# A change to a kernel

A Trainium2 kernel in raw Bass. Each change is traced through the code before it is run; then its result is given, and at the end why.

## The inputs

The reference program's inputs, by name, type and shape:

~~~text
x: float32 [3125, 256]
src: int32 [50000]
dst: int32 [50000]
edge_weight: float32 [50000]
L0_gnn_fc_w: float32 [3, 256, 256]
L0_gnn_fc_b: float32 [3, 256]
L0_gnn_ch_w: float32 [3, 4, 64, 64]
L0_gnn_ch_b: float32 [3, 4, 64]
L0_gnn_mlp_w: float32 [256, 768]
L0_gnn_mlp_b: float32 [256]
L1_gnn_theta_w: float32 [256, 256]
L1_gnn_theta_b: float32 [256]
L1_gnn_phi_w: float32 [256, 256]
L1_gnn_phi_b: float32 [256]
L2_gnn_W: float32 [256, 256]
L2_gnn_a_left: float32 [8, 32]
L2_gnn_a_right: float32 [8, 32]
L3_gnn_thetas: float32 [3, 256, 256]
L3_gnn_phis: float32 [3, 256, 256]
L3_gnn_gammas: float32 [3, 256]
L3_gnn_betas: float32 [3, 256]
~~~

## The kernel

This version passes the check below. Parts that the changes do not touch are left out, as marked.

~~~python
import concourse.bass as bass
from concourse import mybir
from contextlib import ExitStack, contextmanager
F32 = mybir.dt.float32
BF16 = mybir.dt.bfloat16
F16 = mybir.dt.float16
I32 = mybir.dt.int32
ALU = mybir.AluOpType
ACT = mybir.ActivationFunctionType
AX = mybir.AxisListType
ds = bass.ds
P = 128
N = 3125
E = 50000
D = 256
NT = (N + P - 1) // P
NP = NT * P
LAST = N - (NT - 1) * P
GT = 4
NG = -(-E // (P * GT))
SETS = 6
DEEP = 2 * SETS
ET = NG * GT
EP = ET * P
CHAIN = ET
# ... lines 26 to 28 left out
HEADS = 8
TW = D + HEADS
RW = D + 2 * HEADS
# ... lines 32 to 36 left out
LAYERS = 3
# ... lines 38 to 42 left out
        self.eng, self.sem, self.n, self.turn, self.per, self.at = eng, sem, 0, 0, 0, 0
# ... lines 44 to 61 left out
        self.turn, self.per, self.n = 0, 0, start + turns * per
# ... lines 63 to 78 left out
class Gathered:
    def __init__(self, sem):
        self.sem, self.before = sem, 0
    def arrived(self, eng, dmas):
        eng.wait_ge(self.sem, dmas * 16 + self.before)
    def close(self, dmas):
        self.before += 16 * dmas
class Stage:
# ... lines 87 to 89 left out
    def sem(self, name):
        self.sems.append(self.stack.enter_context(self.nc.semaphore(f"{self.name}_{name}")))
        return self.sems[-1]
# ... lines 93 to 96 left out
        before, Stage.used = Stage.used, sorted(s.num for s in self.sems)
# ... lines 98 to 109 left out
def build(nc, a, out):
    top = ExitStack()
    Stage.used = []
    with top:
# ... lines 114 to 118 left out
        def carve(base, *wanted):
            at, made = 0, []
            for shape, dt in wanted:
                n = 1
                for k in shape:
                    n *= k
                words = n if dt in (F32, I32) else -(-n // 2)
                v = base[:, at:at + words]
                if dt != F32:
                    v = v.bitcast(dt)
                names = "abcd"[:len(shape)]
                if len(shape) > 1:
                    v = v.rearrange(f"p ({' '.join(names)}) -> p {' '.join(names)}", **dict(zip(names, shape)))
                made.append(v)
                at += words
            assert at <= base.shape[1], (at, base.shape)
            return made
        X = sb("X", [P, NT, D])
        ARENA = sb("ARENA", [P, NT * 3 * RW])
        AGW_BASE = ARENA[:, 0:NT * RW]
        AGW = AGW_BASE.rearrange("p (t d) -> p t d", d=RW)
        AGG = AGW[:, :, 0:D]
        C = ARENA[:, NT * RW:NT * 2 * RW].rearrange("p (t d) -> p t d", d=RW)
        YBASE = ARENA[:, NT * 2 * RW:NT * 3 * RW]
# ... lines 143 to 153 left out
        HB = 14
# ... lines 155 to 163 left out
        NST, LOWE = sb("NST", [P, ET]), sb("LOWE", [P, ET])
# ... lines 165 to 170 left out
        before = sb("before", [P, P])
# ... lines 172 to 174 left out
        GW = sb("GW", [P, LAYERS, 2, D])
        GB = sb("GB", [P, LAYERS, D])
        TURNED = sb("TURNED", [P, (3 * LAYERS + 3) * 2 * D])
        MW, TH1, DF1, W2, TH3, DF3 = carve(TURNED, ((LAYERS, 2, D), F32), *[((2, D), F32)] * 3, *[((LAYERS, 2, D), F32)] * 2)
# ... lines 179 to 183 left out
        SRCI, BYSRC = sb("SRCI", [P, ET], I32), sb("BYSRC", [P, ET], I32)
# ... lines 185 to 214 left out
        def setup():
            whole, part = E // CHAIN, E % CHAIN
# ... lines 217 to 227 left out
            steps = ET // HB
            half = steps // 2
            u = NODE_UNROLL
            with Stage(nc, "set") as st:
# ... lines 232 to 234 left out
                (zeroed, filled, prev_in, padded, blank, src_in, dst_in, w_in, gcn_in, x_in, rest_in, cast_dst,
                 hot_sem, made, held, summed, wide, gw_made, gw_moved, chain,
                 spread_sem, picked, rooted, masks, xturned, xt, product, scaled, done, stored, row_stored) = (st.sem(n) for n in names)
# ... lines 238 to 242 left out
                def _(eng):
# ... lines 244 to 261 left out
                    eng.memset(misc[0:1, 0:RW], 0.0).then_inc(zeroed, 1)
                    eng.memset(low_sent, LOW).then_inc(zeroed, 1)
                    eng.wait_ge(zeroed, 8)
                    eng.memset(sent[0:1, D + HEADS:RW], LOW).then_inc(zeroed, 1)
# ... lines 266 to 271 left out
                def _(eng):
                    def edges(columns, flat, sem):
                        eng.dma_start(columns[0:whole, :], flat[0:whole * CHAIN].rearrange("(p t) -> p t", t=CHAIN)).then_inc(sem, 16)
                        eng.dma_start(columns[whole:whole + 1, 0:part], flat[whole * CHAIN:E].rearrange("(o t) -> o t", o=1)).then_inc(sem, 16)
# ... lines 276 to 309 left out
                    for k in range(NT // u):
                        eng.wait_ge(done, (k + 1) * u)
                        eng.dma_start(T[k * u * P:(k + 1) * u * P, :].rearrange("(t p) d -> p t d", p=P),
                                      AGG[:, k * u:(k + 1) * u, :]).then_inc(stored, 16)
# ... lines 314 to 318 left out
                def _(eng):
# ... lines 320 to 359 left out
                    def multiply(t, slot, _):
                        eng.wait_ge(xt, t + 1)
                        if t < 4:
                            eng.wait_ge(held, steps + 2)
                            eng.wait_ge(gw_moved, 2 * LAYERS)
                        else:
                            eng.wait_ge(scaled, t - 3)
                        for k in range(2):
                            last = eng.matmul(wide_ps[:, t % 4, 0:D], XT[:, slot, k * P:(k + 1) * P], GW[:, 0, k, :],
                                              start=k == 0, stop=k == 1)
                        last.then_inc(product, 1)
                    pipelined(NT, u, eng, (turn, 2), (multiply, 0), flat=True)
                @block.vector
                def _(eng):
                    c = Count(eng, chain)
                    eng.memset(SRCI[pads, part:ET], N).then_inc(padded, 1)
                    eng.memset(dst_i[pads, part:ET], N).then_inc(padded, 1)
                    eng.memset(WE[pads, part:ET], 0.0).then_inc(padded, 1)
# ... lines 378 to 406 left out
                    eng.wait_ge(summed, steps + 1)
# ... lines 408 to 437 left out
                def _(eng):
                    eng.wait_ge(dst_in, 32)
                    eng.wait_ge(padded, 4)
                    eng.activation(DSTF[:, :], dst_i, ACT.Copy).then_inc(cast_dst, 1)
                    eng.sem_inc(held, 2)
                    def hold(first, turns):
                        with eng.Fori(0, turns) as i:
                            for b in range(2):
                                n = i * 2 + (first + b)
                                eng.wait_ge(made, n + 3)
                                eng.activation(HIST[0:HI, ds(n * HB, HB), :],
                                               wide_ps[0:HI, b, 0:HB * LO].rearrange("p (k l) -> p k l", l=LO), ACT.Copy).then_inc(held, 1)
                    hold(0, half // 2)
                    for l in range(LAYERS):
                        eng.wait_ge(gw_made, 2 * l + 1)
                        eng.activation(GW[:, l], wide_ps[:, 2, :].rearrange("p (k d) -> p k d", k=2), ACT.Copy).then_inc(gw_moved, 1)
                        eng.wait_ge(gw_made, 2 * l + 2)
                        eng.activation(GB[:, l, :], wide_ps[:, 3, 0:D], ACT.Copy).then_inc(gw_moved, 1)
# ... lines 456 to 458 left out
                    def take(t, slot, _):
# ... lines 460 to 462 left out
                        eng.activation(XT[:, slot, :], cols[:, t % 3, 0:D], ACT.Copy).then_inc(xt, 1)
                    def scale(t, slot, _):
# ... lines 465 to 469 left out
                        eng.activation(TMP[:, slot, :], wide_ps[:, t % 4, 0:D], ACT.Copy, scale=norm_out[:, t:t + 1]).then_inc(scaled, 1)
# ... lines 471 to 504 left out
        def mark(eng, first, flag, marked):
            for t in range(NT):
                eng.indirect_dma_start(flag, bass.IndirectOffsetOnAxis(ap=first[:, t:t + 1], axis=0),
                                       ones[:, 0:1], None, bounds_check=EP - 1, oob_is_err=False).then_inc(marked.sem, 16)
        def numbers_and_weights_beside(st, name):
            names = ("dhot", "dmade", "raw_in", "ph3_in", "ready", "wmade", "wmoved", "chain", "summed", "above", "spread",
                     "picked", "rooted", "over", "reached")
            (dhot, dmade, raw_in, ph3_in, ready, wmade, wmoved, chain, summed, above, spread_sem,
             picked, rooted, over, reached) = (st.sem(f"side_{n}") for n in names)
# ... lines 514 to 525 left out
            steps = NT // u
# ... lines 527 to 556 left out
            def on_vector(eng):
# ... lines 558 to 573 left out
                def chains(n, w, i):
# ... lines 575 to 585 left out
                    if i == steps:
                        eng.wait_ge(over, done + steps)
# ... lines 588 to 598 left out
                    if i == steps + 2:
                        eng.wait_ge(over, done + steps + 1)
# ... lines 601 to 653 left out
            def on_tensor(eng):
                def extras(g, q, turn):
# ... lines 656 to 670 left out
                    if chain_step(g) is not None:
# ... lines 672 to 680 left out
                        if i == steps + 1:
                            eng.wait_ge(reached, done + steps + 1)
# ... lines 683 to 696 left out
            def on_scalar(eng):
                def extras(g, q, turn):
                    j = turn_of(g - 1)
                    if j is not None:
                        eng.wait_ge(wmade, j + 1)
                        eng.activation(turns[j][1], wp[:, :].rearrange("p (k d) -> p k d", k=2), ACT.Copy).then_inc(wmoved, 1)
# ... lines 703 to 707 left out
        RANKS = ET // RB // 2
        def rank_beside(layer):
            first = (layer - 1) * RANKS
            steps = RANKS
            def beside(st, name):
                names = ("hot", "flipped", "taken", "met", "passed", "ranked")
                hot, flipped, taken, met, passed, ranked = (st.sem(n) for n in names)
# ... lines 715 to 718 left out
                def at(phase, fn):
# ... lines 720 to 723 left out
                def on_vector(eng):
                    eng.sem_inc(ranked, 2)
                    def one_hots(k, b):
# ... lines 727 to 729 left out
                    def places(k, b):
# ... lines 731 to 739 left out
                        eng.tensor_tensor(pos[:, ds((k + first) * RB, RB)], rank[:, 1, :], rank[:, 0, :], ALU.subtract).then_inc(ranked, 1)
# ... lines 741 to 761 left out
                def on_scalar(eng):
                    eng.sem_inc(taken, 1)
                    def take(k, b):
# ... lines 765 to 768 left out
                        eng.activation(rank_tf[0:HI, b, :], turned_hot[0:HI, 0, :], ACT.Copy).then_inc(taken, 1)
# ... lines 770 to 772 left out
        def order_beside(st, name):
            payload, placed, opened, summed, digits_chain = (st.sem(n) for n in ("payload", "placed", "opened", "summed", "digits"))
# ... lines 775 to 781 left out
            def on_vector(eng):
# ... lines 783 to 788 left out
                def one_hots(g, q, turn):
# ... lines 790 to 839 left out
        def node_products(name, stage, w1, out1, w2=None, out2=None, gather=None, table=None, table2=None, scatter=None, marks=None,
# ... lines 841 to 843 left out
            with Stage(nc, name) as st:
                names = ("staged", "turned", "xt", "made", "moved", "done", "chain", "passed", "stored", "selected", "crossed", "mended",
                         "ends_turned", "carried")
                staged, turned, xt, made, moved, done, chain, passed, stored, selected, crossed, mended, ends_turned, carried = (st.sem(n) for n in names)
                got = gathered[0:NT // u]
                if norm is not None:
                    added, aggregated, rooted, factors, apart = (
                        st.sem(n) for n in ("added", "aggregated", "rooted", "factors", "apart"))
# ... lines 852 to 857 left out
                if gather is not None or scatter is not None or marks is not None:
                    @block.gpsimd
                    def _(eng):
                        if gather is not None:
                            rows, index = gather
                            for t in range(NT):
                                got[t % u].arrived(eng, t // u)
                                eng.indirect_dma_start(AGG[:, t, :], None, rows,
                                                       bass.IndirectOffsetOnAxis(ap=index[:, t:t + 1], axis=0)).then_inc(got[t % u].sem, 16)
                        if marks is not None:
                            mark(eng, *marks, scatter_sem)
                        if scatter is not None:
                            source, rows, index = scatter
                            for t in range(NT):
                                eng.wait_ge(done, u + t + 1)
                                eng.indirect_dma_start(rows, bass.IndirectOffsetOnAxis(ap=index[:, t:t + 1], axis=0),
                                                       source[:, t, :], None, bounds_check=EP - 1, oob_is_err=False).then_inc(scatter_sem.sem, 16)
# ... lines 875 to 877 left out
                def _(eng):
# ... lines 879 to 917 left out
                    def ahead(t, slot, turn):
                        if gather is not None:
                            got[slot].arrived(eng, turn + 1)
                            eng.wait_ge(crossed, t + (u + 1))
                            eng.tensor_tensor(tile_of(AGG, t), xps[:, t % 2, 0:D], tile_of(AGG, t), ALU.add).then_inc(mended, 1)
# ... lines 923 to 974 left out
                def _(eng):
                    eng.sem_inc(xt, u)
                    if crossing:
                        eng.wait_ge(ends_turned, 2)
                        eng.activation(CARRY, mps[:, 1, 0:D], ACT.Copy).then_inc(carried, 1)
                    def ahead(t, slot, _):
                        eng.wait_ge(turned, t + (u + 1))
                        eng.wait_ge(made_free, t + 1)
                        eng.activation(C[:, t, 0:D] if keep_turned else XT[:, slot, :], tps[:, t % 2, 0:D], ACT.Copy).then_inc(xt, 1)
# ... lines 984 to 992 left out
                    def keep(t, slot, _):
                        eng.wait_ge(factors, t * 2 + 2)
                        eng.activation(tile_of(X, t), tile_of(X, t), ACT.Identity,
                                       bias=shift[:, slot:slot + 1], scale=factor[:, slot:slot + 1]).then_inc(staged, 1)
# ... lines 997 to 1017 left out
        def stage_gcn(layer):
            def stage(eng, t, slot, chain, staged):
                eng.scalar_tensor_tensor(TMP2[:, slot, :], tile_of(AGG, t), norm_in[:, ds(t, 1)], CHB[:, layer, :],
# ... lines 1021 to 1024 left out
        def gcn_table(layer):
            def out1(eng, t, slot, ps):
                return eng.activation(TMP[:, slot, :], ps, ACT.Copy, scale=norm_out[:, ds(t, 1)])
            def out2(eng, t, slot, ps, done):
                eng.tensor_tensor(tile_of(X, t), ps[:, D:2 * D], tile_of(X, t), ALU.add)
                eng.scalar_tensor_tensor(tile_of(AGG, t), GB[:, layer, :], norm_out[:, ds(t, 1)], TMP[:, slot, :],
                                         ALU.mult, ALU.add).then_inc(done, 1)
            return out1, out2
        def nothing_beside(st, name):
            return {}
        def edge_pass(name, index, ops, mask, weighted, beside=nothing_beside, picks=()):
            op0, op1 = ops
            sets = SETS if weighted or picks else DEEP
            U = 2 * sets
            more, = carve(AGW_BASE, ((SETS * GT, D), F32))
            def slot(g, k):
                at = g % sets * GT + k
# ... lines 1042 to 1048 stand in the diff
                got = gathered[0:sets]
                stored = [st.sem(f"stored{b}") for b in range(OB // 2)]
                moved, linked = (st.sem(n) for n in ("moved", "linked"))
                if weighted:
# ... lines 1053 to 1058 stand in the diff
                flat = side.get("flat", True)
                def beside_on(engine, eng):
                    return side[engine](eng) if engine in side else ([], [])
                block = st.block()
                @block.sync
                def _(eng):
                    def store(g, q, turn):
                        if g % 2:
                            eng.wait_ge(linked, g * GT + (GT + 8))
                            pair = O[:, g % OB - 1:g % OB + 1, :, :].rearrange("p g k d -> p (g k) d")
                            eng.dma_start(PRC[:, (g - 1) * GT:(g + 1) * GT, :], pair).then_inc(stored[g % OB // 2], 16)
                    early, late = beside_on("sync", eng)
                    pipelined(NG, U, eng, *early, (store, 0), *late, flat=flat)
                    for b in range(OB // 2):
                        eng.wait_ge(stored[b], 16 * -(-(NG // 2 - b) // (OB // 2)))
                @block.gpsimd
                def _(eng):
                    for g in range(NG):
                        q = g % sets
                        if g >= sets and weighted:
# ... lines 1079 to 1081 left out
                        for k in range(GT - (g in pick_of)):
                            t = g * GT + k
                            eng.indirect_dma_start(slot(g, k), None, T,
                                                   bass.IndirectOffsetOnAxis(ap=index[:, t:t + 1], axis=0)).then_inc(got[q].sem, 16)
                @block.tensor
                def _(eng):
                    def spread_nodes(i):
                        if i < len(picks):
                            eng.wait_ge(laid, i + 1)
                            if i >= 2:
                                eng.wait_ge(hots, (i - 1) * BITS)
                            eng.matmul(rows_ps[:, i % 2, 0:P], ones[:, :], diag[:, i % 2, :], start=True, stop=True).then_inc(spread, 1)
                    def pick(g, q, turn):
                        if g not in pick_of:
                            return
                        i = pick_of[g]
# ... lines 1098 to 1110 stand in the diff
                    if steps:
                        pipelined(NG, U, eng, *steps, flat=flat)
                    if "tensor_end" in side:
                        side["tensor_end"](eng)
                @block.scalar
                def _(eng):
                    def move(g, q, turn):
                        got[g % sets].arrived(eng, dmas(g))
                        for h in range(2):
                            eng.wait_ge(linked, g * GT + (2 * h + 2))
                            bank = mv[:, 2 * (q % 2) + h, :]
                            for k in range(2):
# ... lines 1123 to 1130 stand in the diff
                def _(eng):
                    eng.sem_inc(linked, 8)
                    def link(g, q, turn):
                        for k in range(GT):
                            if k == 0 and g >= OB and g % 2 == 0:
                                eng.wait_ge(stored[g % OB // 2], g // OB * 16)
                            if not weighted:
                                if k == 0:
                                    got[g % sets].arrived(eng, dmas(g))
                                here = slot(g, k)
                                if k == GT - 1 and g in pick_of:
                                    eng.wait_ge(used, (pick_of[g] + 1) * BITS)
                                    here = made_ps[:, pick_of[g] % 4, 0:D]
# ... lines 1144 to 1153 left out
                    def lay_out(g, q, turn):
                        if g in pick_of:
# ... lines 1156 to 1158 left out
                            eng.tensor_scalar(diag[:, i % 2, :], ident[:, :], node_of[:, g:g + 1], None, ALU.mult).then_inc(laid, 1)
                    def one_hots(g, q, turn):
                        if g in pick_of:
                            i = pick_of[g]
                            eng.wait_ge(spread, i + 1)
                            for c in range(BITS):
                                if i >= 2:
                                    eng.wait_ge(used, (i - 2) * BITS + c + 1)
                                at = slice(c * CH, (c + 1) * CH)
                                eng.tensor_tensor(hot_rows[:, i % 2, at, :], rows_ps[:, i % 2, 0:P].unsqueeze(1).broadcast_to([P, CH, P]),
                                                  key[:, at].unsqueeze(2).broadcast_to([P, CH, P]), ALU.is_equal).then_inc(hots, 1)
                    if picks:
# ... lines 1171 to 1177 stand in the diff
                        side["vector_end"](eng)
            for q in range(sets):
                got[q].close(dmas(NG - 1 - (NG - 1 - q) % sets))
        CT = C[:, :, 0:D].rearrange("p t (k n) -> p t k n", k=2)
        BNS, BMV, BF = sb("BNS", [P, 2, 7, 6]), sb("BMV", [P, 2, 2]), sb("BF", [P, 2, 2])
        def batch_norm(name, layer, gather, w1=None, table=None, out_rows=None):
            u = NODE_UNROLL
            SELS, CARRY, HALVES = carve(GBASE, ((u, P), F32), ((D,), F32), ((2, P), F32))
            with Stage(nc, name) as st:
                names = ("chain", "selected", "crossed", "mended", "ends_turned", "carried", "turned", "evicted", "rooted", "normed",
                         "made", "moved", "stored", "spread", "rooted_rows", "scaled_rows", "done")
                (chain, selected, crossed, mended, ends_turned, carried, turned, evicted, rooted, normed,
                 made, moved, stored, spread, rooted_rows, scaled_rows, done) = (st.sem(n) for n in names)
# ... lines 1191 to 1195 left out
                def _(eng):
                    rows, index = gather
                    for t in range(NT):
                        got[t % u].arrived(eng, t // u)
                        eng.indirect_dma_start(AGG[:, t, :], None, rows,
                                               bass.IndirectOffsetOnAxis(ap=index[:, t:t + 1], axis=0)).then_inc(got[t % u].sem, 16)
                @block.tensor
                def _(eng):
# ... lines 1204 to 1212 left out
                    def turn(t):
# ... lines 1214 to 1217 left out
                        for k in range(2):
                            at = slice(k * P, (k + 1) * P)
                            eng.matmul(tps[:, t % 2, at], AGG[0:n, t, at], ident[0:n, :], start=True, stop=False)
                            last = eng.matmul(tps[:, t % 2, at], C[0:n, t, at], ident[0:n, :], start=False, stop=True)
# ... lines 1222 to 1239 left out
                def _(eng):
                    eng.wait_ge(ends_turned, 2)
                    eng.activation(CARRY, ps[:, 1, 0:D], ACT.Copy).then_inc(carried, 1)
# ... lines 1243 to 1248 left out
                    for c in range(NT // u):
                        for k in range(2):
                            tiles = CT[:, c * u:(c + 1) * u, k, :]
                            eng.activation(tiles, tiles, ACT.Relu, bias=BF[:, k, 1:2], scale=BF[:, k, 0:1]).then_inc(normed, 1)
                    if w1 is None:
                        for c in range(NT // u):
                            at = slice(c * u, (c + 1) * u)
                            eng.wait_ge(spread, c + 1)
                            eng.activation(RST[:, at], RST[:, at], ACT.Sqrt).then_inc(rooted_rows, 1)
                            eng.wait_ge(scaled_rows, c + 1)
                            for t in range(c * u, (c + 1) * u):
                                eng.activation(X[:, t, :], X[:, t, :], ACT.Identity, bias=NMR[:, t:t + 1], scale=RST[:, t:t + 1]).then_inc(done, 1)
                @block.vector
                def _(eng):
# ... lines 1263 to 1295 left out
                    c.link(eng.tensor_tensor(BF[:, :, 1], BETT[:, 2 * layer:2 * layer + 2], BF[:, :, 1], ALU.subtract))
                    eng.sem_inc(rooted, 1)
                    if w1 is not None:
                        for t in range(NT):
                            eng.wait_ge(made, t + 1)
                            eng.tensor_copy(AGG[:, t, :], ps[:, t % 4, 0:D]).then_inc(moved, 1)
                        return
                    def rows_of(k):
# ... lines 1304 to 1313 left out
                        at = slice(k * u, (k + 1) * u)
                        c.link(eng.tensor_scalar(RST[:, at], MV[:, at, 1], EPS, None, ALU.add))
                        eng.sem_inc(spread, 1)
                    def factors_of(k):
                        at = slice(k * u, (k + 1) * u)
                        eng.wait_ge(rooted_rows, k + 1)
                        c.link(eng.reciprocal(RST[:, at], RST[:, at]))
                        c.link(eng.scalar_tensor_tensor(NMR[:, at], MV[:, at, 0], -1.0, RST[:, at], ALU.mult, ALU.mult))
# ... lines 1322 to 1328 left out
                def _(eng):
                    for k in range(NT // u):
                        if w1 is not None:
                            eng.wait_ge(moved, (k + 1) * u)
                            eng.dma_start(table[k * u * P:(k + 1) * u * P, :].rearrange("(t p) d -> p t d", p=P),
                                          AGG[:, k * u:(k + 1) * u, :]).then_inc(stored, 16)
# ... lines 1335 to 1341 left out
            for g in got:
                g.close(u)
        def all_beside(*parts):
            def beside(st, name):
                sides = [part(st, name) for part in parts]
                def steps_on(engine):
                    def steps(eng):
                        lists = [side[engine](eng) for side in sides if engine in side]
                        return [x for early, _ in lists for x in early], [x for _, late in lists for x in late]
                    return steps
# ... lines 1352 to 1364 stand in the diff
                                last = eng.matmul(own[:, g % 2, 0:D], CT[:, g, k, :], w[:, k, :], start=k == 0, stop=k == 1 and bias is None)
                            if bias is not None:
                                last = eng.matmul(own[:, g % 2, 0:D], ones[0:1, :], bias[0:1, :], start=False, stop=True)
# ... lines 1368 to 1375 stand in the diff
                return dict(tensor=on_tensor, scalar=on_scalar)
            return beside
        def copy_to(dst):
            def out1(eng, t, slot, ps):
                return eng.activation(tile_of(dst, t), ps, ACT.Copy)
            return out1
        def flow_l0():
            for l in range(LAYERS):
                edge_pass(f"e{l}", SRCI, (ALU.mult, ALU.add), NST, True, rank_beside(l) if l else numbers_and_weights_beside)
                if l < LAYERS - 1:
                    out1, out2 = gcn_table(l + 1)
                    node_products(f"n{l + 1}", stage_gcn(l), GW[:, l + 1], out1, MW[:, l], out2,
                                  gather=(PR, end_sum), table=(AGG, T), crossing=0)
                else:
                    def out1(eng, t, slot, ps):
                        return eng.activation(TMP[:, slot, :], ps, ACT.Copy)
# ... lines 1392 to 1394 left out
        def flow_l1():
            def add_bias(eng, t):
                return eng.tensor_tensor(tile_of(X, t), tile_of(X, t), MB[:, :], ALU.add)
            node_products("n4", None, DF1, copy_to(AGG), table=(AGG, T), norm=(add_bias,), marks=(first_src, flag_src),
                          keep_turned=True)
            edge_pass("e3", SRCI, (ALU.add, ALU.max), LOWE, False, all_beside(order_beside, own_term_beside(TH1, B1)))
        def attention_pass():
            W1, W2_ = BT + 1, BT + 2
            raw = YBASE[:, 0:ET * HEADS]
            HW = HEADS * W2_
            ER, WL, WM, EM, run, zed, lrelu, score, prob, DEN, low_by, same_by, scaled_row, first_i, er_first = carve(
                AGW_BASE, ((ET + 2, HEADS), F32), ((NB, W2_), F32), ((NB, W2_), F32), ((2, 2, HW), F32), ((HW,), F32),
# ... lines 1407 to 1411 left out
            with Stage(nc, "att") as st:
                got = gathered[0:SETS]
                stored = [st.sem(f"stored{b}") for b in range(OB)]
                names = ("raw_in", "first", "er_in", "flags_in", "masks", "packed", "chain", "scored", "expd", "dens", "rowed", "weighed", "linked",
                         "dens_in", "rescaled", "made")
                (raw_in, first, er_in, flags_in, masks, packed, chain, scored, expd, dens, rowed, weighed, linked,
                 dens_in, rescaled, made) = (st.sem(n) for n in names)
# ... lines 1419 to 1422 left out
                def _(eng):
                    eng.dma_start(raw, ERE.rearrange("(p c) h -> p (c h)", p=P)).then_inc(raw_in, 16)
                    eng.wait_ge(masks, 1)
                    eng.dma_start(LOWE[:, :], flag_src.rearrange("(p c) o -> p (c o)", p=P)).then_inc(flags_in, 16)
# ... lines 1427 to 1432 left out
                    for k in range(OB):
                        eng.wait_ge(stored[k], 16 * -(-(NG - k) // OB))
                @block.gpsimd
                def _(eng):
                    eng.wait_ge(first, 1)
                    eng.indirect_dma_start(er_first, None, ERT, bass.IndirectOffsetOnAxis(ap=first_i, axis=0)).then_inc(er_in, 16)
                    for g in range(NG):
# ... lines 1440 to 1442 left out
                        for k in range(GT):
                            t = g * GT + k
                            eng.indirect_dma_start(G[:, q * GT + k, :], None, T2,
                                                   bass.IndirectOffsetOnAxis(ap=SRCI[:, t:t + 1], axis=0)).then_inc(got[q].sem, 16)
                @block.scalar
                def _(eng):
                    def pack(b, q, turn):
# ... lines 1450 to 1454 left out
                        for window, by in ((WL, low_by[:, q % 2, 0:HW]), (WM, same_by[:, q % 2, :])):
                            eng.activation(heads(by), window[:, ds(b, 1), :].broadcast_to([P, HEADS, W2_]), ACT.Copy)
# ... lines 1457 to 1460 left out
                        eng.activation(heads(EM[:, q % 2, 0])[:, :, 1:W1], rows.rearrange("p t h -> p h t"), ACT.Copy).then_inc(packed, 1)
# ... lines 1462 to 1469 left out
                    def rows_of_block(b, q, turn):
# ... lines 1471 to 1475 left out
                        eng.activation(OA[:, q % 2, :, TW:RW], heads(EM[:, q % 2, 1])[:, :, 1:W1].rearrange("p h t -> p t h"), ACT.Copy).then_inc(rowed, 1)
                    pipelined(NB, U, eng, (pack, 1), (exps, 1), (rows_of_block, 0), flat=True)
                @block.vector
                def _(eng):
# ... lines 1480 to 1500 left out
                    def soft(b, q, turn):
# ... lines 1502 to 1522 left out
                        eng.tensor_tensor(score[:, i], lrelu[:, 0], lrelu[:, 1], ALU.subtract).then_inc(scored, 1)
# ... lines 1524 to 1575 left out
        def attention_nodes(w1, table):
            u = NODE_UNROLL
            ONE = 4 * u
            with Stage(nc, "comb") as st:
# ... lines 1580 to 1582 left out
                (chain, expd, scored, turned, back, maxed, weights, weighted, selected, crossed, filled,
                 weighed, pooled, spread, rooted_rows, scaled_rows, staged, xturned, xt, made, moved, moved_last,
                 stored) = (st.sem(n) for n in names)
# ... lines 1586 to 1605 left out
                def _(eng):
                    for t in range(NT):
                        got = gathered[t // u]
                        eng.indirect_dma_start(YW[:, t, :], None, PA, bass.IndirectOffsetOnAxis(ap=end_sum[:, t:t + 1], axis=0)).then_inc(got.sem, 16)
# ... lines 1610 to 1615 left out
                def _(eng):
                    eng.transpose(t8[H8, 0:P], ENDS_A[:, TW:RW], ident[:, :]).then_inc(turned, 1)
                    eng.wait_ge(maxed, 2)
                    eng.transpose(tk, S8[H8, 1, :], ident[H8, H8]).then_inc(back, 1)
                    eng.wait_ge(weighted, 3)
                    for t in range(NT):
# ... lines 1622 to 1625 left out
                        eng.matmul(across[:, t % 3, TW:RW], SELS[:, t % RING, 1, :], ends[:, TW:RW], start=True, stop=True).then_inc(crossed, 1)
# ... lines 1627 to 1644 left out
                def _(eng):
                    eng.wait_ge(weights, 1)
                    eng.activation(zc[:, 3], zc[:, 2], ACT.Exp).then_inc(weights, 1)
                    for t in range(NT):
                        eng.wait_ge(crossed, t + 1)
                        eng.activation(AGW[:, t, 0:TW], across[:, t % 3, 0:TW], ACT.Copy).then_inc(filled, 1)
                        eng.activation(AGW[:, t, TW:RW], across[:, t % 3, TW:RW], ACT.Identity, bias=ALONE[:, 0, t:t + 1]).then_inc(filled, 1)
# ... lines 1652 to 1657 left out
                    def evict(t):
                        eng.wait_ge(made, t + 1)
                        eng.activation(AGG[:, t, :], mps[:, t % 2, 0:D], ACT.Copy).then_inc(moved, 1)
                    square_roots(0)
                    square_roots(1)
                    for k in range(NT // u):
                        eng.wait_ge(scaled_rows, k + 1)
                        for t in range(k * u, (k + 1) * u):
                            eng.activation(X[:, t, :], X[:, t, :], ACT.Identity, bias=NMR[:, t:t + 1], scale=RST[:, t:t + 1]).then_inc(staged, 1)
                        for t in range(k * u, (k + 1) * u):
                            eng.wait_ge(xturned, t + 1)
                            eng.activation(C[:, t, 0:D], tps[:, t % 2, 0:D], ACT.Copy).then_inc(xt, 1)
# ... lines 1670 to 1674 left out
                def _(eng):
# ... lines 1676 to 1687 left out
                    eng.tensor_tensor(ends[:, 0:D].rearrange("p (h d) -> p h d", h=HEADS), ENDS_A[:, 0:D].rearrange("p (h d) -> p h d", h=HEADS),
                                      zc[:, 3].unsqueeze(2).broadcast_to([P, HEADS, D // HEADS]), ALU.mult).then_inc(weighted, 1)
                    eng.tensor_tensor(ends[:, D:TW], ENDS_A[:, D:TW], zc[:, 3], ALU.mult).then_inc(weighted, 1)
                    eng.tensor_copy(ends[:, TW:RW], tk).then_inc(weighted, 1)
# ... lines 1692 to 1696 left out
                    def scores(k):
# ... lines 1698 to 1707 left out
                        c.link(eng.tensor_tensor(z_[:, :, T], l_[:, :, T], top_[:, T].unsqueeze(1).broadcast_to([P, 3, u, HEADS]), ALU.subtract))
# ... lines 1709 to 1760 left out
                    for t in range(ONE, NT):
                        eng.wait_ge(made, t + 1)
                        eng.tensor_copy(AGG[:, t, :], mps[:, t % 2, 0:D]).then_inc(moved_last, 1)
                @block.sync
                def _(eng):
                    for k in range(NT // u):
# ... lines 1767 to 1770 left out
                        eng.dma_start(table[k * u * P:(k + 1) * u * P, :].rearrange("(t p) d -> p t d", p=P),
                                      AGG[:, k * u:(k + 1) * u, :]).then_inc(stored, 16)
                    eng.wait_ge(stored, NT // u * 16)
            for k in range(NT // u):
                gathered[k].close(u)
        def flow_l2():
            def out2(eng, t, slot, ps, done):
                eng.tensor_copy(tile_of(C[:, :, D:RW], t), ps[:, D:D + 2 * HEADS]).then_inc(done, 1)
            def own_term(eng, t):
                return eng.tensor_tensor(tile_of(AGG, t), tile_of(C[:, :, 0:D], t), tile_of(AGG, t), ALU.add)
            def positive(eng, t):
                return eng.scalar_tensor_tensor(tile_of(X, t), tile_of(AGG, t), 0.0, tile_of(X, t), ALU.max, ALU.add)
            node_products("n5", None, W2, copy_to(C[:, :, 0:D]), WA, out2, table=(C[:, :, 0:TW], T2), table2=(C[:, :, TW:RW], ERT),
# ... lines 1784 to 1793 stand in the diff
                    batch_norm(f"bn{l}", l, (PR, end_src), out_rows=out)
        setup()
        flow_l0()
        flow_l1()
        flow_l2()
        flow_l3()
INPUTS = ["x", "src", "dst", "edge_weight",
          "L0_gnn_fc_w", "L0_gnn_fc_b", "L0_gnn_ch_w", "L0_gnn_ch_b", "L0_gnn_mlp_w", "L0_gnn_mlp_b",
          "L1_gnn_theta_w", "L1_gnn_theta_b", "L1_gnn_phi_w", "L1_gnn_phi_b",
          "L2_gnn_W", "L2_gnn_a_left", "L2_gnn_a_right",
# ... lines 1804 to 1818 left out
~~~

## The check

Each version is built for the chip and then run in the instruction-level simulator with its race detector on. The run must end, and the outputs must be finite and agree with the reference within bounds. A version can fail by a data race, a semaphore race, a deadlock, NaN or inf, wrong values, a read of memory that it has not written, or a refusal by the build. The simulator fills memory that was never written with NaN and refuses most reads of bytes that still belong to an earlier tile.

## Change 1, to the kernel above

~~~diff
--- before.py
+++ after.py
@@ -1042,7 +1042,12 @@
                 return G[:, at, 0:D] if at < SETS * GT else more[:, at - SETS * GT, :]
             pick_of = {g: i for i, g in enumerate(picks)}
             CH, BITS = 5, NT // 5
-            hot_rows, diag, node_of, key = carve(YBASE, ((2, NT, P), F32), ((2, P), F32), ((NG,), F32), ((NT,), F32))
+            high, hot_rows, diag, node_of, key = carve(YBASE, ((NT, D), BF16), ((2, NT, P), BF16), ((2, P), F32), ((NG,), F32), ((NT,), F32))
+            SPLIT, RES = 3, GW[:, :, :, :].rearrange("p l k d -> p (l k) d")
+            def split_tiles(g):
+                return range(g * SPLIT, min((g + 1) * SPLIT, NT))
+            def lower(j):
+                return AGW_BASE[:, j * RW:j * RW + D].bitcast(BF16).rearrange("p (k d) -> p k d", k=2)
             def dmas(g):
                 return sum(GT - (k in pick_of) for k in range(g % sets, g + 1, sets))
             with Stage(nc, name) as st:
@@ -1053,6 +1058,7 @@
                     mv = st.stack.enter_context(nc.psum_tensor(f"{name}_mv", [P, 4, 2 * D], F32))
                 if picks:
                     keyed, laid, spread, hots, used = (st.sem(n) for n in ("keyed", "laid", "spread", "hots", "used"))
+                    highs, rests, mids, lows = (st.sem(n) for n in ("highs", "rests", "mids", "lows"))
                     rows_ps = st.stack.enter_context(nc.psum_tensor(f"{name}_pr", [P, 2, 512], F32))
                     made_ps = st.stack.enter_context(nc.psum_tensor(f"{name}_pm", [P, 4, 512], F32))
                 side = beside(st, name)
@@ -1098,13 +1104,17 @@
                         if i == 0:
                             spread_nodes(0)
                         spread_nodes(i + 1)
+                        if i == 0:
+                            eng.wait_ge(lows, NT)
                         if i >= 4:
                             eng.wait_ge(linked, (picks[i - 4] + 1) * GT + 8)
                         for c in range(BITS):
                             eng.wait_ge(hots, i * BITS + c + 1)
                             for j in range(c * CH, (c + 1) * CH):
                                 n = P if j < NT - 1 else LAST
-                                last = eng.matmul(made_ps[:, i % 4, 0:D], hot_rows[0:n, i % 2, j, :], AGG[0:n, j, :], start=j == 0, stop=j == NT - 1)
+                                for k, part in enumerate((high[0:n, j, :], lower(j)[0:n, 0, :], lower(j)[0:n, 1, :])):
+                                    last = eng.matmul(made_ps[:, i % 4, 0:D], hot_rows[0:n, i % 2, j, :], part,
+                                                      start=j == 0 and k == 0, stop=j == NT - 1 and k == 2)
                             last.then_inc(used, 1)
                     early, late = beside_on("tensor", eng)
                     steps = [*early, *([(pick, 0)] if picks else []), *late]
@@ -1123,8 +1133,16 @@
                                 last = eng.activation(bank[:, k * D:(k + 1) * D], slot(g, 2 * h + k), ACT.Copy,
                                                       scale=WE[:, ds(g * GT + (2 * h + k), 1)])
                             last.then_inc(moved, 1)
+                    def take_high(g, q, turn):
+                        for j in split_tiles(g):
+                            eng.activation(high[:, j, :], AGG[:, j, :], ACT.Copy).then_inc(highs, 1)
+                    def take_middle(g, q, turn):
+                        for j in split_tiles(g):
+                            eng.wait_ge(rests, j + 1)
+                            eng.activation(lower(j)[:, 0, :], RES[:, j % (2 * SPLIT), :], ACT.Copy).then_inc(mids, 1)
                     early, late = beside_on("scalar", eng)
-                    steps = [*early, *([(move, 0)] if weighted else []), *late]
+                    splitting = [(take_high, 2), (take_middle, 1)] if picks else []
+                    steps = [*early, *splitting, *([(move, 0)] if weighted else []), *late]
                     if steps:
                         pipelined(NG, U, eng, *steps, flat=flat)
                 @block.vector
@@ -1171,7 +1189,17 @@
                         eng.tensor_copy(node_of[:, :], index.rearrange("p (g k) -> p g k", k=GT)[:, :, GT - 1]).then_inc(keyed, 1)
                         eng.tensor_scalar(key[:, :], iota_b[:, 0:NT], float(P), iota_p[:, 0:1], ALU.mult, ALU.add).then_inc(keyed, 1)
                         eng.wait_ge(keyed, 2)
-                    picking = [(lay_out, 7), (one_hots, 5)] if picks else []
+                    def take_rest(g, q, turn):
+                        for j in split_tiles(g):
+                            eng.wait_ge(highs, j + 1)
+                            if j >= 2 * SPLIT:
+                                eng.wait_ge(lows, j - 2 * SPLIT + 1)
+                            eng.tensor_tensor(RES[:, j % (2 * SPLIT), :], AGG[:, j, :], high[:, j, :], ALU.subtract).then_inc(rests, 1)
+                    def take_low(g, q, turn):
+                        for j in split_tiles(g):
+                            eng.wait_ge(mids, j + 1)
+                            eng.tensor_tensor(lower(j)[:, 1, :], RES[:, j % (2 * SPLIT), :], lower(j)[:, 0, :], ALU.subtract).then_inc(lows, 1)
+                    picking = [(take_rest, 1), (take_low, 0), (lay_out, 7), (one_hots, 5)] if picks else []
                     early, late = beside_on("vector", eng)
                     pipelined(NG, U, eng, *early, *picking, (link, 0), *late, flat=flat, head=0 if flat else U)
                     if "vector_end" in side:
@@ -1352,13 +1380,14 @@
                 ends = {k: side[k] for side in sides for k in side if k.endswith("_end")}
                 return dict({engine: steps_on(engine) for engine in ("vector", "tensor", "scalar", "sync")}, **ends)
             return beside
-        def own_term_beside(w, bias=None):
+        def own_term_beside(w, bias=None, after=0):
             def beside(st, name):
                 made, moved = st.sem("own_made"), st.sem("own_moved")
                 own = st.stack.enter_context(nc.psum_tensor(f"{name}_own", [P, 2, 512], F32))
                 def on_tensor(eng):
-                    def multiply(g, q, turn):
-                        if g < NT:
+                    def multiply(at, q, turn):
+                        g = at - after
+                        if 0 <= g < NT:
                             if g >= 2:
                                 eng.wait_ge(moved, g - 1)
                             for k in range(2):
@@ -1368,8 +1397,9 @@
                             last.then_inc(made, 1)
                     return [], [(multiply, 0)]
                 def on_scalar(eng):
-                    def move(g, q, turn):
-                        if g < NT:
+                    def move(at, q, turn):
+                        g = at - after
+                        if 0 <= g < NT:
                             eng.wait_ge(made, g + 1)
                             eng.activation(C[:, g, 0:D], own[:, g % 2, 0:D], ACT.Copy).then_inc(moved, 1)
                     return [], [(move, 0)]
@@ -1784,10 +1814,10 @@
                           scatter=(C[:, :, TW:RW], ERE, first_dst), gather=(PR, end_max), norm=(own_term, positive), crossing=1)
             attention_pass()
             attention_nodes(TH3[:, 0], T)
-        PICKS = [g for g in range(NG) if g * 28 // NG != (g - 1) * 28 // NG]
+        PICKS = [9 + i * 87 // 37 for i in range(38)]
         def flow_l3():
             for l in range(LAYERS):
-                edge_pass(f"e{5 + l}", BYSRC, (ALU.add, ALU.max), LOWE, False, own_term_beside(DF3[:, l]), picks=PICKS)
+                edge_pass(f"e{5 + l}", BYSRC, (ALU.add, ALU.max), LOWE, False, own_term_beside(DF3[:, l], after=12), picks=PICKS)
                 if l < LAYERS - 1:
                     batch_norm(f"bn{l}", l, (PR, end_src), w1=TH3[:, l + 1], table=T)
                 else:
~~~

### Trace

1. Hunks in order:
   - Carve of `YBASE`: adds `high` (NT,D) BF16 and makes `hot_rows` BF16. Adds `SPLIT=3`, `RES` (all of `GW` as 6 slots of 256), `split_tiles`, and `lower(j)`, a bf16 view over `AGG` tile j.
   - Semaphores: `highs`, `rests`, `mids`, `lows`.
   - Tensor: the first pick waits `lows >= NT`, and three bf16 matmuls per tile replace one fp32 matmul.
   - Scalar: `take_high` (lead 2), `take_middle` (lead 1).
   - Vector: `take_rest` (lead 1), `take_low` (lead 0), placed before `lay_out` and `one_hots`.
   - `own_term_beside`: `after` shifts its work, to 12 in `flow_l3`.
   - `PICKS`: 38 groups, 9 to 96, instead of 28 from 0.

2. Space. NT=25, D=256, RW=272, NG=98. `YBASE` has 25*272 = 6800 words. The carve takes 3200 (`high`) + 3200 (`hot_rows`, 6400 bf16) + 256 + 98 + 25 = 6779. The assert holds. No SBUF tensor is added. PSUM with picks is rows 2 + made 4 + own 2 = 8 banks, as before.

3. `lower(j)`. It is `AGW_BASE[:, j*RW:j*RW+D]`, the same 256 words as `AGG[:, j, :]`, seen as 512 bf16 in two rows of 256. The middle part takes words 0..127 and the low part words 128..255. The offset is 1088*j bytes, which is aligned. `more` also lies in `AGW_BASE`, but with picks `sets` is 6, so `at` is at most 23 and `slot` never returns `more`.

4. Is `AGG` destroyed before a reader is done? `take_high(j)` reads it and increments `highs`. `take_rest` waits `highs >= j+1`, reads `AGG` and `high`, writes `RES`, and increments `rests`. `take_middle` waits `rests >= j+1` before it overwrites the first half. `take_low` waits `mids >= j+1` before it writes the second half. Both full-tile reads precede both writes. Gathers read DRAM `T`. After the pass, `batch_norm` refills `AGG` by its own gather from `PR`. The previous stage stores the table from `AGG`; `attention_nodes` prints `eng.wait_ge(stored, NT // u * 16)`. The matching end of `batch_norm` is left out, though its table must also be in DRAM before this pass gathers it.

5. `RES` ring of six. For tile 6, `take_rest` waits `lows >= 1`, which is `take_low(0)` done. Tile 24 waits `lows >= 19`, tile 18, which has the same slot 0. Scalar's read of that slot precedes `mids`, which precedes that `lows`. The same-engine read of `RES` in `take_low` is covered through `rests`, `mids` and the wait. The Trainium skill's page "VectorE: DVE Perf Modes" says the DRAIN alone does not make a same-engine read-after-write safe; this chain is a semaphore wait, so it does not rest on the DRAIN.

6. Can the ring deadlock? Taking a lead as how many groups ahead a function runs, vector turn g runs `take_rest(g+1)`, then `take_low(g)`. The largest tile of `take_rest(g+1)` is 3g+5, waiting `lows >= 3g`. Turn g-1's `take_low(g-1)` leaves exactly 3g. Scalar turn g runs `take_high(g+2)`, then `take_middle(g+1)`, which needs `rests` from vector turn g. Vector's `take_rest(g+1)` needs `highs` from scalar turn g-1. At the start, high(0), high(1), middle(0) meet rest(0), rest(1), low(0) without a cycle. The last group with tiles is 8: range(24, 25). Group 9 gives range(27, 25), which is empty. `lows` ends at 25 = NT.

7. First pick, g=9. Tensor does nothing in turns 0 to 8, as multiply needs `at >= 12`. At turn 9 it runs `spread_nodes(0)` (needs `laid >= 1`, vector turn 2), then `spread_nodes(1)` (pick 11, `laid >= 2`, vector turn 4), then waits `lows >= 25` (vector turn 8). Is vector held before turn 8's `take_low`? `one_hots(9)` in turn 4 needs `spread >= 1`, issued before the `lows` wait. `one_hots(11)` in turn 6 needs `spread >= 2`, also before it. `one_hots(13)` is i=2 and needs `spread >= 3` and `used >= 1`, which come only after the `lows` wait. It falls in turn 8, and `take_low` is listed ahead of it there. Links for g up to 8 need no pick. This closes, narrowly.

8. After turn 8, with picks 9, 11, 13, 16, 18, 20, 23, 25, 27, 30: `one_hots` of pick i runs at turn p_i-5 and needs tensor pick i-1, which for i-1 >= 4 waits for the link of pick i-5. For i=5 that is link(9) against turn 15. For i=9 it is link(18) against turn 25. At the end, i=37 gives 9+87 = 96 and i=32 gives 84, so link(84) against turn 91. `used` for i-2 needs only older links. Pick i's `spread_nodes(i+1)` needs `lay_out` at p_(i+1)-7, which is no later than turn p_i-4. The lines opening `lay_out` are left out. `spread_nodes(38)` is skipped by `i < len(picks)`.

9. Gather counts. `dmas(g)` subtracts one per picked group of that set, and gpsimd issues `GT - (g in pick_of)`. Both use `pick_of`, and the final `close` uses the same function. The picks are distinct, spaced 2 or 3. Group 97 is not picked.

10. Matmul. Both operands are bf16, n by 128 and n by 256, with n = 53 on tile 24, and the output is fp32 inside one bank. `start` is set only at j=0, k=0 and `stop` only at j=24, k=2. Other groups open meanwhile use other banks: `rows_ps` for spreads, `own` for multiply. The PSUM page clears bits only in the bank written, so the sum survives. `used` still rises once per c, on the fifteenth matmul, so the `hot_rows` reuse waits keep their counts.

11. Values. One-hots 0 and 1 are exact in bf16. The node numbers stay fp32 in `diag`, `rows_ps` and `key`, so the comparison is not narrowed. High, middle and low carry about 24 bits together, the remainders are taken in fp32, and PSUM sums in fp32. Is casting a rounding of the table? Only at the level of fp32 itself. A pad index N = 3125 = 24*128+53 matches no row below n=53 and gives zero, as in the fp32 form.

12. Operand legality. `take_high` reads and writes SBUF. `one_hots` reads one PSUM input and writes bf16 to SBUF. No bf16 is written to PSUM. The new vector ops are elementwise subtracts, not accumulations, and their two SBUF inputs start at partition 0, so the quadrant hazard does not arise.

13. `GW` as scratch. Its printed readers are setup's multiply and `GW[:, l + 1]` in `flow_l0`, finished before `flow_l3`. The later weights `TH3`, `DF3` live in `TURNED`, another tensor. Every `RES` slot is written by `take_rest` before it is read. Lines that might alias `GW` are left out.

14. Own term. With after=12, g runs 0 to 24 at turns 12 to 36, inside 98. `made` and `moved` still count from g, so `moved >= g-1` and `made >= g+1` hold their meaning. Scalar has no vector dependence past turn 8, so its moves follow tensor. `C` and `CT` are not touched by the split. The e3 call keeps `after=0`.

15. Weighing. No race, wrong count or illegal operand was found. The riskiest new access is the in-place overwrite of `AGG` by `lower(j)`. It is closed by `eng.wait_ge(rests, j + 1)`, `eng.wait_ge(mids, j + 1)`, and `eng.wait_ge(lows, NT)` ahead of the matmuls. The tightest order is turn 8, closed by `take_low` standing before `one_hots`. The remaining doubt is in the left-out body of `pipelined` and any hidden use of `GW`. The forecast is a pass.

Verdict before the run: it passes the check (chance of passing: 86 in 100).

### Result

The version passed the check. It also gave the right result on a Trainium2 chip.

## Why change 1 passed

A near version deadlocked:

~~~text
DeadlockException: Deadlock detected!
simulate(): machine quiescent with 46 timeline(s) still parked — deadlock:
  core 0 I-31964: parked on SemWait { wait: SyncWait { sync_type: semaphore, id: 162, ant_name: Some("e5_linked"), wait_mode: sem_ge_imm, wait_value: Some(32), wait_reg: None }, receive_overhead_ns: 0 }
  core 0 I-32184: parked on SemWait { wait: SyncWait { sync_type: semaphore, id: 162, ant_name: Some("e5_linked"), wait_mode: sem_ge_imm, wait_value: Some(28), wait_reg: None }, receive_overhead_ns: 8 }
[cut]
~~~

From that version to this one:

~~~diff
--- before.py
+++ after.py
@@ -1381,11 +1381,12 @@
                 return dict({engine: steps_on(engine) for engine in ("vector", "tensor", "scalar", "sync")}, **ends)
             return beside
-        def own_term_beside(w, bias=None):
+        def own_term_beside(w, bias=None, after=0):
             def beside(st, name):
                 made, moved = st.sem("own_made"), st.sem("own_moved")
                 own = st.stack.enter_context(nc.psum_tensor(f"{name}_own", [P, 2, 512], F32))
                 def on_tensor(eng):
-                    def multiply(g, q, turn):
-                        if g < NT:
+                    def multiply(at, q, turn):
+                        g = at - after
+                        if 0 <= g < NT:
                             if g >= 2:
                                 eng.wait_ge(moved, g - 1)
@@ -1397,6 +1398,7 @@
                     return [], [(multiply, 0)]
                 def on_scalar(eng):
-                    def move(g, q, turn):
-                        if g < NT:
+                    def move(at, q, turn):
+                        g = at - after
+                        if 0 <= g < NT:
                             eng.wait_ge(made, g + 1)
                             eng.activation(C[:, g, 0:D], own[:, g % 2, 0:D], ACT.Copy).then_inc(moved, 1)
@@ -1816,5 +1818,5 @@
         def flow_l3():
             for l in range(LAYERS):
-                edge_pass(f"e{5 + l}", BYSRC, (ALU.add, ALU.max), LOWE, False, own_term_beside(DF3[:, l]), picks=PICKS)
+                edge_pass(f"e{5 + l}", BYSRC, (ALU.add, ALU.max), LOWE, False, own_term_beside(DF3[:, l], after=12), picks=PICKS)
                 if l < LAYERS - 1:
                     batch_norm(f"bn{l}", l, (PR, end_src), w1=TH3[:, l + 1], table=T)
~~~

The fragile spot is vector turn 4. There `one_hots(9)` executes `eng.wait_ge(spread, i + 1)` for `spread >= 1`, and tensor issues that spread only in its turn 9.

The near version ran the own term from turn 0:
- Vector had finished `take_rest(5)`, so `rests` = 18. It stopped before `link(4)`, with `linked` = 8 + 16 = 24.
- Scalar completed `move(4)`, so `moved` = 5. In turn 5, `take_middle(6)` needs `rests >= 19`.
- Tensor's `multiply(7)` needs `moved >= 6` and stopped before turn 9.

That closes a cycle: vector, tensor, scalar, vector.

The message fits. The wait for 32 is likely sync's `store` at g=5, since 5*4+4+8 = 32. The wait for 28 is likely a left-out wait that needs `link(4)`. Both exceed 24.

With `g = at - after` and `0 <= g < NT`, multiply and move start at turn 12. Tensor reaches pick 9 freely and issues both first spreads before `eng.wait_ge(lows, NT)`. With `spread` issued, vector passes `one_hots(9)`, and scalar finishes the split, whose last `take_middle` is in turn 7, with no `move` to wait for tensor's `made` before turn 12. The rule comes from the code: in-order engine streams must not close a ring of semaphore waits.

The trace in hindsight. The forecast was right. Step 7 decided it: "Tensor does nothing in turns 0 to 8, as multiply needs `at >= 12`", with both first spreads ahead of the `lows` wait. It did not trace the ring through `moved` and `rests` that the shift avoids.

Step 8 is false in "needs tensor pick i-1, which for i-1 >= 4 waits for the link of pick i-5": `spread_nodes(i + 1)` precedes that wait. The real need is pick i-2 complete, hence the link of pick i-6; for i=6, link(9) against turn 18. Its stricter bound still holds.

Steps 6 to 8 assumed the left-out `pipelined`, steps 4 and 13 left-out lines. The pass settles these for the simulator, and the chip result was right too.

To carry over. When new split steps make scalar wait on vector, follow each engine's turns with the side work included. Check that tensor can reach the first spread that vector's earlier-running `one_hots` awaits, without needing scalar turns that vector itself holds back.
